# A change to a kernel

A Trainium2 kernel in raw Bass. Each change is traced through the code before it is run; then its result is given, and at the end why.

## The inputs

From the reference program:

~~~python
kernel_name = 'mk_seq_preln_d2_jaxref_r4_a6b921'
~~~

The reference program's inputs, by name, type and shape:

~~~text
L0_attn_X: float32 [2, 2048, 256]
L0_attn_Wq: float32 [256, 256]
L0_attn_Wv: float32 [256, 256]
L0_attn_q_norm_w: float32 [16, 16]
L0_attn_v_norm_w: float32 [16, 16]
L0_ffn_Wg: float32 [16, 256]
L0_ffn_bg: float32 [16]
L0_ffn_Wgu: float32 [16, 256, 512]
L0_ffn_bgu: float32 [16, 512]
L0_ffn_Wd: float32 [16, 256, 256]
L0_ffn_bd: float32 [16, 256]
L1_attn_w_down_q: float32 [128, 256]
L1_attn_w_down_kv: float32 [128, 256]
L1_attn_w_up_q: float32 [1024, 128]
L1_attn_w_up_k: float32 [1024, 128]
L1_attn_w_up_v: float32 [1024, 128]
L1_attn_w_out: float32 [256, 1024]
L1_attn_ln_scale: float32 [256]
L1_attn_ln_bias: float32 [256]
L1_ffn_gate_w: float32 [64, 256]
L1_ffn_w_gate: float32 [64, 192, 256]
L1_ffn_w_up: float32 [64, 192, 256]
L1_ffn_w_down: float32 [64, 256, 192]
~~~

## The kernel

This version passes the check below. Parts that the changes do not touch are left out, as marked.

~~~python
import numpy as np
import concourse.bass as bass
from concourse import mybir
from contextlib import ExitStack
F32 = mybir.dt.float32
F32R = mybir.dt.float32r
BF16 = mybir.dt.bfloat16
U32 = mybir.dt.uint32
ACT = mybir.ActivationFunctionType
ALU = mybir.AluOpType
X = mybir.AxisListType.X
B, L, D = 2, 2048, 256
T = B * L
P = 128
NT = T // P
# ... lines 16 to 18 left out
H, DH = 16, 64
PAIRS = B * H // 2
QB = 512
NQB = L // QB
KC = L // P
E0, K0, F0 = 16, 2, 256
E1, K1_, F1 = 64, 8, 192
CAP = 64
# ... lines 27 to 34 left out
def const_at(name):
    at = 0
# ... lines 37 to 70 left out
        self.eng, self.sem, self.base, self.n = eng, sem, 0, 0
# ... lines 72 to 76 left out
        self.base, self.n = base, 0
# ... lines 78 to 89 left out
def stand_alone(eng, turns):
    eng.sem_inc(turns, 1)
class Kernel:
# ... lines 93 to 95 left out
    def build(self):
        nc = self.nc
        self.x_acc = nc.dram_tensor("x_acc", (T, D), F32)
# ... lines 99 to 110 left out
        with ExitStack() as keep:
# ... lines 112 to 129 left out
            with ExitStack() as moe1:
                self.WR = 18
                self.sid = moe1.enter_context(nc.sbuf_tensor("sid", [P, E1 // 2], U32))
                self.sid_up = moe1.enter_context(nc.sbuf_tensor("sid_up", [CAP, E1 // 2], U32))
# ... lines 134 to 139 left out
    def const(self, name):
        a, b = const_at(name)
        return self.C[:, a:b]
    def scope(self, stage):
        ctx, nc = ExitStack(), self.nc
        sb = lambda name, shape, dt=F32: ctx.enter_context(nc.sbuf_tensor(f"{stage}_{name}", shape, dt))
        ps = lambda name, shape, dt=F32: ctx.enter_context(nc.psum_tensor(f"{stage}_{name}", shape, dt))
# ... lines 147 to 154 left out
    def linear_attention(self):
        nc, ins, x = self.nc, self.ins, self.x
        ctx, sb, ps, sem = self.scope("la")
        E, K, Q = E0, K0, NT // 4
# ... lines 159 to 161 left out
        with ctx:
# ... lines 163 to 167 left out
            mv1, mv2 = sb("mv1", [P, NT, 2]), sb("mv2", [P, NT, 2])
            std1, std2 = sb("std1", [P, NT]), sb("std2", [P, NT])
            rstd1, rstd2 = sb("rstd1", [P, NT]), sb("rstd2", [P, NT])
            nb1, nb2 = sb("nb1", [P, NT]), sb("nb2", [P, NT])
# ... lines 172 to 182 left out
            at = sb("at", [P, H0, P])
# ... lines 184 to 211 left out
            names = ["consts", "const_ready", "weights", "norms", "router", "biases", "fill_ready", "zero_ready", "zeroed", "filled",
                     "padded", "pq_ready", "fixed", "stat_ready", "mv1_ready", "std1_ready", "rstd1_ready", "nb1_ready",
                     "xn_ready", "tq_ready", "xnT_ready", "qv_ready", "sq_ready", "qc_ready", "ss_ready", "rt_ready",
# ... lines 215 to 221 stand in the diff
            ident, causal, iota = self.const("ident"), self.const("causal"), self.const("iota")[:, 0:E]
            blocks, parity = self.const("blocks"), self.const("parity")
            block = ctx.enter_context(nc.Block())
            BW = D
            room = at[0:E].rearrange("p h l -> p (h l)")
# ... lines 227 to 234 left out
            def tile(t):
                return 0 <= t < NT
            def kvs(t):
                return t - t // TB
            def sums(t):
# ... lines 240 to 244 left out
            def _(sp):
# ... lines 246 to 262 left out
                for acc in (self.x_odd, self.out_odd):
                    for n in range(0, NT, 8):
                        sp.dma_start(acc[:].rearrange("(n p) d -> p n d", p=P)[:, n:n + 8], xr[:]).then_inc(s["zeroed"], 16)
# ... lines 266 to 271 left out
                        .then_inc(s["experts_in"], 16)
                    sp.dma_start(self.wd0[:, e], ins["Wd"][e].rearrange("(c p) n -> p c n", p=P))\
                        .then_inc(s["experts_in"], 16)
# ... lines 275 to 294 stand in the diff
                pool.memset(self.eps[:, 0:1], LN_EPS).then_inc(s["const_ready"], 1)
                pool.memset(self.eps[:, 1:2], RMS_EPS).then_inc(s["const_ready"], 1)
                pool.memset(self.ones_bf[:], 1.0).then_inc(s["const_ready"], 1)
# ... lines 298 to 302 left out
                def normed(t):
# ... lines 304 to 308 left out
                    pool.tensor_tensor(qn[:, t % 3].rearrange("p (h d) -> p h d", d=D0),
                                       qc[:, t % 2, 0:D].rearrange("p (h d) -> p h d", d=D0),
                                       factor[:, 0:H0].broadcast_to([P, H0, D0]), ALU.mult).then_inc(s["qn_ready"], 1)
# ... lines 312 to 315 left out
                    pool.tensor_tensor(vn[:, t % RV, :, 0::2, :],
                                       qc[:, t % 2, D:].rearrange("p (g r d) -> p g r d", r=2, d=D0),
                                       factor.broadcast_to([P, H0 // 2, 2, D0]), ALU.mult).then_inc(s["vn_ready"], 1)
                def add_state(t):
# ... lines 320 to 322 left out
                    if t % TB > 1:
                        pool.wait_ge(s["state_ready"], sums(t))
                    pool.tensor_tensor(state[:, (t + 1) % 2], state[:, t % 2], kvm[:, t % 2], ALU.add)\
                        .then_inc(s["state_ready"], 1)
                def scatter(t):
# ... lines 328 to 330 left out
                    pool.wait_ge(s["staged"], q + 1)
# ... lines 332 to 343 left out
                for r in range(2):
                    pool.wait_ge(s[f"scat{r}"], 16 * K * NT // 2)
            @block.vector
            def _(dve):
                link = Chain(dve, s["own"])
                dve.memset(seen[:], 0.0).then_inc(s["seen_ready"], 1)
                dve.memset(onesf[:], 1.0).then_inc(s["fixed"], 1)
                dve.wait_ge(s["consts"], 16)
                dve.tensor_copy(self.tri[:], self.const("before")).then_inc(s["fixed"], 1)
                def measure(t, src_ready, mv, done):
                    own = stats[:, int(mv is mv2), t % 2]
                    dve.wait_ge(*src_ready)
                    if t > 1:
                        dve.wait_ge(done, t - 1)
                    link(dve.bn_stats(own, x[:, t]))
                    dve.bn_aggr(mv[:, t], own).then_inc(done, 1)
                def factors(q, mv, std, rstd, nb, name):
                    at4 = slice(4 * q, 4 * q + 4)
                    dve.wait_ge(s[f"std{name}_ready"], q + 1)
                    dve.reciprocal(rstd[:, at4], std[:, at4]).then_inc(s[f"rstd{name}_ready"], 1)
                    dve.wait_ge(s[f"rstd{name}_ready"], q + 1)
                    dve.scalar_tensor_tensor(nb[:, at4], mv[:, at4, 0], -1.0, rstd[:, at4], ALU.mult, ALU.mult)\
                        .then_inc(s[f"nb{name}_ready"], 1)
# ... lines 367 to 384 left out
                def update(t):
                    if t % TB != LAST:
                        dve.wait_ge(s["kv_ready"], kvs(t + 1))
                        if t > 1:
                            dve.wait_ge(s["state_ready"], sums(t - 1))
# ... lines 390 to 392 left out
                    dve.wait_ge(s["o_ready"], t + 1)
                    dve.tensor_tensor(x[:, t], ps_o[:, 0:D], x[:, t], ALU.add).then_inc(s["xa_ready"], 1)
                def logits(q):
# ... lines 396 to 398 left out
                    dve.tensor_tensor(lg[:], ps_l.rearrange("p (t e) -> p t e", t=4),
                                      bg[:].unsqueeze(1).broadcast_to([P, 4, E]), ALU.add).then_inc(s["lg_ready"], 1)
                def choose(q):
# ... lines 402 to 415 left out
                    with nc.allow_low_precision(reason="sums of one-hot rows: 0 or 1"):
                        dve.tensor_tensor(mask[:, q % 2], hot[:, :, 0], hot[:, :, 1], ALU.add).then_inc(s["mask_ready"], 1)
                def counted(q):
                    dve.wait_ge(s["pos_ready"], q + 1)
                    dve.tensor_tensor(hotp[:], hot[:], ps_p.rearrange("p (t e) -> p t e", t=4).unsqueeze(2)
                                      .broadcast_to([P, 4, K, E]), ALU.mult).then_inc(s["pos_read"], 1)
                def place(q):
                    with nc.allow_low_precision(reason="counts up to 32"):
                        link(dve.tensor_reduce(msum[:], mask[:, q % 2].rearrange("p t e -> p e t"), X, ALU.add))
                        dve.tensor_tensor(seen[:], seen[:], msum[:], ALU.add).then_inc(s["seen_ready"], 1)
                    dve.wait_ge(s["pos_read"], q + 1)
# ... lines 427 to 429 left out
                    dve.tensor_copy(entry[:, q % 2].bitcast(U32)[:, :, :, 0],
                                    self.const("token")[:, 4 * q:4 * q + 4].unsqueeze(2).broadcast_to([P, 4, K]))\
                        .then_inc(s["staged"], 1)
                def split_biases():
                    dve.wait_ge(s["biases"], 16)
                    part = Chain(dve, s["bias_split"])
                    part(dve.tensor_copy(bpart[:, 0], bsrc))
                    part(dve.tensor_tensor(brest, bsrc, bpart[:, 0], ALU.subtract))
                    part(dve.tensor_copy(bpart[:, 1], brest))
                    part(dve.tensor_tensor(bsrc, brest, bpart[:, 1], ALU.subtract))
# ... lines 440 to 445 stand in the diff
                        factors(0, mv1, std1, rstd1, nb1, "1")
                        dve.wait_ge(s["norms"], 16)
                        dve.tensor_tensor(pq[:], parity.unsqueeze(1).broadcast_to([P, DC, 2]),
                                          normw[:, :, 0:1].broadcast_to([P, DC, 2]), ALU.mult).then_inc(s["pq_ready"], 1)
                        link(dve.tensor_tensor(blocksw[:], blocks.unsqueeze(1).broadcast_to([P, DC, P]),
                                               normw[:, :, 0:1].broadcast_to([P, DC, P]), ALU.mult))
# ... lines 452 to 469 left out
                    if tile(i):
                        measure(i, (s["xa_ready"], i + 1), mv2, s["mv2_ready"])
                    t = i + 10
# ... lines 473 to 479 stand in the diff
                    if tile(j - 1) and (j - 1) % 4 == 3:
                        place((j - 1) // 4)
                dve.wait_ge(s["fixed"], 2)
                dve.wait_ge(s["cnt_ready"], 1)
                link(dve.tensor_scalar(cnt[:], ps_p[:, 0:E], float(P - 1), None, ALU.add))
# ... lines 485 to 506 left out
            def _(act):
# ... lines 508 to 520 left out
                def keys(t):
# ... lines 522 to 524 left out
                    act.activation(xnT[:, t % RT], ps_t[:, 0], ACT.Copy).then_inc(s["xnT_ready"], 1)
                def queries(t):
# ... lines 527 to 537 left out
                    act.activation(qf[:, t % 3], ps_t[:, 1].rearrange("p (c l) -> p c l", c=DC), ACT.Copy).then_inc(s["q_ready"], 1)
                def squares(t):
# ... lines 540 to 546 left out
                    act.activation(qc[:, t % 2], ps_qv[:], ACT.Copy).then_inc(s["qc_ready"], 1)
                def outputs(t):
                    act.wait_ge(s["oT_ready"], t + 1)
                    if t > 1:
                        act.wait_ge(s["o_ready"], t - 1)
# ... lines 552 to 599 left out
            def _(pe):
# ... lines 601 to 629 left out
                def keys(t):
# ... lines 631 to 746 left out
    def experts(self):
        nc = self.nc
        F, N = F0, ST0 + 1
# ... lines 750 to 753 left out
        ctx, sb, ps, sem = self.scope("ex")
        with ctx:
# ... lines 756 to 776 left out
            ident = self.const("ident")
# ... lines 778 to 872 left out
            def _(act):
# ... lines 874 to 893 left out
                def scaled(i):
# ... lines 895 to 944 left out
    def project(self):
        nc, ins = self.nc, self.ins
        ctx, sb, ps, sem = self.scope("pj")
        W = H * DH
        CH = 512
        NC = T // CH
        TC = CH // P
        QT = NT // 4
        G = W // (2 * P)
        RR = 4
        with ctx:
# ... lines 956 to 985 left out
            ident = self.const("ident")
            block = ctx.enter_context(nc.Block())
            down_at = (ps_c, ps_t)
            acc = self.x_acc[:].rearrange("(n p) d -> p n d", p=P)
# ... lines 990 to 993 left out
            def _(sp):
                def load(q):
                    part = slice(q * QT, (q + 1) * QT)
# ... lines 997 to 1001 left out
                for c in range(NC):
                    b, at = c * CH // L, slice(c * CH % L, c * CH % L + CH)
# ... lines 1004 to 1025 left out
            def _(dve):
                link = Chain(dve, s["own"])
                def statistics(q):
                    part, p = slice(q * QT, (q + 1) * QT), q % 2
# ... lines 1030 to 1057 left out
                def rotate(c, i):
                    n = c * 2 * G + i
                    at = slice(c * CH % L, c * CH % L + CH)
# ... lines 1061 to 1208 left out
    def softmax_attention(self):
        nc = self.nc
        SLOTS = NQB * KC // 2
        PER = SLOTS // NQB
        PAHEAD = PER + 5
        HEADS = B * H
# ... lines 1215 to 1220 stand in the diff
            k2 = [sb(f"k2_{i}", [P, L], F32R) for i in range(2)]
            q1 = [sb(f"q1_{i}", [P, L], F32R) for i in range(2)]
            q2 = [sb(f"q2_{i}", [P, L], F32R) for i in range(2)]
            qp = sb("qp", [P, L], F32R)
            raw = [sb(f"raw_{i}", [P, L], F32R) for i in range(2)]
# ... lines 1226 to 1253 stand in the diff
                    sp.dma_start(raw[hh][0:DH].bitcast(F32), self.qT[bass.ds(pr, 1), hh].squeeze(0)).then_inc(s[f"raw{hh}"], 16)
                    sp.dma_start(raw[hh][DH:P].bitcast(F32), self.kT[bass.ds(pr, 1), hh].squeeze(0)).then_inc(s[f"raw{hh}"], 16)
                def load_qk(pr, hh):
                    k = self.kT[bass.ds(pr, 1), hh].squeeze(0)
                    q = self.qT[bass.ds(pr, 1), hh].squeeze(0)
                    for dst, src in ((k1[hh][0:DH], k), (q1[hh][0:DH], q), (q1[hh][DH:P], q), (k2[hh][0:DH], k)):
                        sp.dma_start(dst.bitcast(F32), src).then_inc(s[f"kq{hh}"], 16)
                def low_parts(pr, hh, i):
                    sp.wait_ge(s["low_ready"], pr * (2 * NQB) + (hh * NQB + i + 1))
                    stand_alone(sp, s["turns"])
                    at = slice(i * QB, (i + 1) * QB)
                    for dst, src in ((k1[hh][DH:P, at], low[DH:P, i % 2]), (q2[hh][0:DH, at], low[0:DH, i % 2])):
                        sp.dma_start(dst.bitcast(F32), src.bitcast(F32)).then_inc(s[f"low{i % 2}"], 16)
                def load_v(pr, hh):
                    src = self.vT[bass.ds(pr, 1), :, :, hh * DH:(hh + 1) * DH].squeeze(0)
                    sp.dma_start(vf[:, hh], src).then_inc(s[f"v{hh}"], 16)
                def rows(pr, hh, qb):
                    sp.wait_ge(s["nm_ready"], pr * (2 * NQB) + (hh * NQB + qb + 1))
                    stand_alone(sp, s["turns"])
                    at = slice(qb * QB, (qb + 1) * QB)
# ... lines 1274 to 1285 stand in the diff
                        if not (first and hh == 0):
                            sp.wait_ge(s["s_full"], pr * (2 * SLOTS) + hh * SLOTS)
                            stand_alone(sp, s["turns"])
                        load_qk(*after)
                    for qb in range(NQB):
                        if qb > 0:
                            store_o(pr, hh, qb - 1)
                        elif hh == 1:
# ... lines 1294 to 1303 left out
                def ahead(pr, hh):
                    sp.wait_ge(s["u_full"], pr * (2 * SLOTS) + (hh + 1) * SLOTS)
# ... lines 1306 to 1319 left out
                for pr in range(1, PAIRS - 1):
                    for hh in range(2):
                        head(pr, hh, False, False)
                        ahead(pr, hh)
                        if pr * 2 + hh == H:
                            for ob in range(2):
                                sp.wait_ge(s[f"o{ob}_out"], 32 + 64 * H)
                            sp.dma_start(dn[:], self.heads_flat(self.den, 0)).then_inc(s["den"], 16)
                        if pr * 2 + hh == H + 2:
                            sp.wait_ge(s["recip"], 3)
                            for part, src in ((0, rh), (1, rl)):
                                sp.dma_start(self.heads_flat(self.rden[part], 0), src[:].bitcast(F32)).then_inc(s["rden"], 16)
                head(PAIRS - 1, 0, False, False)
                head(PAIRS - 1, 1, False, True)
                store_o(PAIRS - 1, 1, NQB - 1)
                for ob in range(2):
                    sp.wait_ge(s[f"o{ob}_out"], 32 + 32 * HEADS * NQB // 2)
                sp.wait_ge(s["rden"], 32)
# ... lines 1338 to 1400 stand in the diff
                    qb, i = j // PER, j % PER
                    dve.wait_ge(s["u_full"], base * SLOTS + (j + 1))
                    dve.tensor_reduce(mx[:, qb % 2, 2 * i:2 * i + 2], ps_u[:], X, ALU.max).then_inc(s["u_max"], 1)
                def stabilisers(base, hh, j):
                    qb = j // PER
                    dve.wait_ge(s["u_max"], base * SLOTS + (j + 1))
                    dve.tensor_reduce(mg[:], mx[:, qb % 2].rearrange("p (t k) -> p t k", k=4), X, ALU.max)\
                        .then_inc(s["mg_ready"], 1)
                    if not isinstance(base, int) or base > 0:
                        dve.wait_ge(s[f"row{qb}"], base * 32)
                    dve.wait_ge(s["mg_ready"], base * NQB + (qb + 1))
                    dve.tensor_scalar(nmh[:, qb], mg[:], -1.0, None, ALU.mult).then_inc(s["own"], 1)
                    dve.wait_ge(s["own"], base * NQB + (qb + 1))
# ... lines 1414 to 1422 stand in the diff
                    nxt = pr * 2 + (hh + 1)
                    for n in range(SLOTS):
                        if n + 1 < SLOTS or prepare:
                            low_part(g, n + 1)
                        i = n - 7
                        cutting = prepare and 0 <= i < 2 * NQB and i % 2 == 0
                        if cutting:
                            cut_low(nxt, 1 - hh, pr + hh, i // 2)
                        j = n + PAHEAD
                        if j < SLOTS:
# ... lines 1433 to 1440 stand in the diff
                            if j < SLOTS:
                                stabilisers(g, hh, j)
                            elif prepare:
                                stabilisers(nxt, 1 - hh, j - SLOTS)
                def reciprocals(step):
# ... lines 1446 to 1448 left out
                        return
                    dve.wait_ge(s["recip"], step)
                    if step == 1:
# ... lines 1452 to 1458 stand in the diff
                for j in range(PAHEAD):
                    maxima(0, 0, j)
                    if j % PER == PER - 1:
                        stabilisers(0, 0, j)
                low_part(0, 0)
                for pr in range(PAIRS - 1):
                    head(pr, 0, True)
                    head(pr, 1, True)
                head(PAIRS - 1, 0, True)
                head(PAIRS - 1, 1, False)
# ... lines 1469 to 1482 stand in the diff
                    if not isinstance(g, int) or g > 0:
                        act.wait_ge(s["u_full"], g * SLOTS + ((qb + 1) * PER - SLOTS))
                    at = slice(qb * QB, (qb + 1) * QB)
                    act.activation(qp[:, at].rearrange("d (t p) -> d t p", t=NQB),
                                   q1[hh][:, at].bitcast(F32).rearrange("d (p t) -> d t p", t=NQB), ACT.Copy)\
                        .then_inc(s["qp_ready"], 1)
                def pair(pr, last=False):
# ... lines 1490 to 1498 stand in the diff
                        if n % PER == 2 and n > PER:
                            output(pr * 2 + (n - PER) // SLOTS, (n - PER) % SLOTS // PER)
                        elif n == 2 and pr > 0:
                            output(pr * 2 - 1, NQB - 1)
                for qb in range(NQB):
                    gather_queries(0, 0, 0, qb)
                for pr in range(PAIRS):
                    pair(pr, pr == PAIRS - 1)
# ... lines 1507 to 1513 stand in the diff
                        pe.wait_ge(s[f"kq{hh}"], half * 64 + 64)
                        for b in range(2):
                            pe.wait_ge(s[f"low{b}"], base * 64 + 64)
                    if not isinstance(base, int) or base > 0 or j > 0:
                        pe.wait_ge(s["u_max"], base * SLOTS + j)
                    if i == 0:
                        pe.wait_ge(s["qp_ready"], base * NQB + qb + 1)
                    tile = qp[:, qb * QB + i // 2 * P:qb * QB + (i // 2 + 1) * P]
                    for w in range(2):
                        kb = i % 2 * 2 + w
                        m = pe.matmul(ps_u[:, w], tile, k1[hh][:, kb * QB:(kb + 1) * QB],
                                      start=True, stop=True)
                    m.then_inc(s["u_full"], 1)
                def scores(g, hh, half, n, j):
                    if n >= SLOTS:
# ... lines 1529 to 1535 stand in the diff
                    ks, qs = slice(c * P, (c + 1) * P), slice(qb * QB, (qb + 1) * QB)
                    out = ps_s[:, n % 2, j * QB:(j + 1) * QB]
                    pe.matmul(out, k1[hh][:, ks], q1[hh][:, qs], start=True, stop=False)
                    m = pe.matmul(out, k2[hh][0:MROW + 2, ks], q2[hh][0:MROW + 2, qs], start=False, stop=True)
                    if j == 1:
                        m.then_inc(s["s_full"], 1)
                def values(g, hh, n, j):
                    qb, c2 = n // PER, n % PER
# ... lines 1544 to 1561 stand in the diff
                        if n + 2 < SLOTS or prepare:
# ... lines 1563 to 1568 stand in the diff
                        elif prepare:
                            products(nxt, 1 - hh, pr + hh, j - SLOTS)
                        values(g, hh, n, 1)
# ... lines 1572 to 1575 left out
                        scores(0, 0, 0, n, j)
                for pr in range(PAIRS - 1):
                    head(pr, 0, True)
# ... lines 1579 to 1584 stand in the diff
        G = H // 2
        CH = 512
        NC = T // CH
# ... lines 1588 to 1591 left out
        K = K1_
        ROUNDS = CAP // 8
        with ctx:
# ... lines 1595 to 1628 left out
            ps_v = ps("ps_v", [P, CH])
# ... lines 1630 to 1634 left out
            ident = self.const("ident")
            block = ctx.enter_context(nc.Block())
            @block.sync
            def _(sp):
                def load(c):
                    b, at = c * CH // L, slice(c * CH % L, c * CH % L + CH)
                    sp.dma_start(oT[:, c % OB], self.o_dram[b * G:(b + 1) * G, :, at].rearrange("g p l -> p g l"))\
                        .then_inc(s[f"o{c % OB}"], 16)
                    for part in range(2):
                        sp.dma_start(rows[part * 2 * G:(part + 1) * 2 * G, c % OB].bitcast(F32),
                                     self.rden[part, b * 2 * G:(b + 1) * 2 * G, at]).then_inc(s[f"r{c % OB}"], 16)
# ... lines 1646 to 1700 left out
            def _(dve):
# ... lines 1702 to 1708 left out
                def add(c, t):
# ... lines 1710 to 1718 left out
                def factors(c):
                    dve.wait_ge(s["std_ready"], c + 1)
                    if c > 1:
                        dve.wait_ge(s["xn_ready"], (c - 1) * TC)
                    link(dve.reciprocal(rs[:, c % 2], std[:, c % 2]))
                    dve.scalar_tensor_tensor(nb[:, c % 2], mv[:, c % 2, :, 0], -1.0, rs[:, c % 2], ALU.mult, ALU.mult)\
                        .then_inc(s["ln_ready"], 1)
# ... lines 1726 to 1752 left out
                def rounds(p, ks):
                    dve.wait_ge(s["v_copied"], p + 1)
                    for k in ks:
                        at = slice(8 * k, 8 * k + 8)
# ... lines 1757 to 1768 left out
                dve.tensor_tensor(rl[:], rd[:], rh[:].bitcast(F32), ALU.subtract).then_inc(s["low_ready"], 1)
# ... lines 1770 to 1790 left out
                for k in range(ROUNDS):
                    at = slice(8 * k, 8 * k + 8)
# ... lines 1793 to 1798 left out
                N = E1 // 2
# ... lines 1800 to 1804 left out
            def _(act):
                def xn_tiles(c):
# ... lines 1807 to 1809 left out
                    for t in range(TC):
                        act.activation(xn[:, c % 2, t, 0:D], xs[:, c % 2, t], ACT.Identity, bias=nb[:, c % 2, t:t + 1],
                                       scale=rs[:, c % 2, t:t + 1]).then_inc(s["xn_ready"], 1)
# ... lines 1813 to 1908 left out
    def expert_pairs(self):
        nc = self.nc
        ctx, sb, ps, sem = self.scope("ep")
        N = E1 // 2
        F = F1
        FK = F1 // 2
        RING = 8
# ... lines 1916 to 1920 left out
        with ctx:
# ... lines 1922 to 1936 left out
            ident = self.const("ident")
# ... lines 1938 to 1944 left out
            def _(pool):
# ... lines 1946 to 1956 left out
                for i in range(N):
                    for h in range(2):
# ... lines 1959 to 1961 left out
                        to = (self.sid[0:CAP], self.sid_up[:])[h][:, i:i + 1]
# ... lines 1963 to 2019 left out
            def _(act):
# ... lines 2021 to 2034 left out
                for i in range(N):
# ... lines 2036 to 2047 left out
                    act.activation(y[halves[1], i % YR], ps_y[halves[1], i % 2, 0:D], ACT.Identity,
                                   scale=xg[halves[1], i % RING, D + N + i:D + N + i + 1]).then_inc(s["y1_ready"], 1)
# ... lines 2050 to 2068 left out
    def add_odd(self):
        nc = self.nc
        ctx, sb, ps, sem = self.scope("ao")
        QUARTERS = 4
        with ctx:
# ... lines 2074 to 2077 left out
            def part(q, of=None):
# ... lines 2079 to 2133 left out
~~~

## The check

Each version is built for the chip and then run in the instruction-level simulator with its race detector on. The run must end, and the outputs must be finite and agree with the reference within bounds. A version can fail by a data race, a semaphore race, a deadlock, NaN or inf, wrong values, a read of memory that it has not written, or a refusal by the build. The simulator fills memory that was never written with NaN and refuses most reads of bytes that still belong to an earlier tile.

## Change 1, to the kernel above

~~~diff
--- before.py
+++ after.py
@@ -215,7 +215,7 @@
                      "rr_ready", "qn_ready", "vn_ready", "q_ready", "a_ready", "at_ready", "oT_ready", "oTs_ready", "o_ready",
                      "xa_ready", "kv_ready", "kvm_ready", "state_ready", "mv2_ready", "std2_ready", "rstd2_ready",
                      "nb2_ready", "xr_ready", "t2_ready", "xrT_ready", "l_ready", "lg_ready", "own", "mask_ready",
-                     "pos_ready", "pos_read", "seen_ready", "staged", "scat0", "scat1", "cnt_ready", "x_out", "xr0_out", "xr1_out",
+                     "pos_ready", "pos_read", "seen_ready", "staged", "scat0", "scat1", "cnt_ready", "xa0_out", "xa1_out", "xr0_out", "xr1_out",
                      "bias_split", "bias_out", "experts_in"]
             names += [f"x{q}" for q in range(Q)]
             s = {n: sem(n) for n in names}
@@ -275,20 +275,22 @@
                 acc = self.x_acc[:].rearrange("(n p) d -> p n d", p=P)
                 rows = self.xn_dram[:].rearrange("(n p) d -> p n d", p=P)
                 def load_bias(q):
-                    sp.wait_ge(s["x_out"], 16 * (q + 1))
+                    sp.wait_ge(s[f"xa{q % 2}_out"], 16 * (q // 2 + 1))
                     for e in (2 * q, 2 * q + 1):
                         sp.dma_start(self.bgu0[:, e], ins["bgu"][e].partition_broadcast(P)).then_inc(s["experts_in"], 16)
                 for q in range(Q):
                     sp.wait_ge(s["xa_ready"], 4 * q + 4)
-                    sp.dma_start(acc[:, 4 * q:4 * q + 4], x[:, 4 * q:4 * q + 4]).then_inc(s["x_out"], 16)
+                    sp.dma_start(acc[:, 4 * q:4 * q + 4], x[:, 4 * q:4 * q + 4]).then_inc(s[f"xa{q % 2}_out"], 16)
                     sp.wait_ge(s["xr_ready"], 4 * q + 4)
                     sp.dma_start(rows[:, 4 * q:4 * q + 4], xr[:, q % 2 * 4:q % 2 * 4 + 4]).then_inc(s[f"xr{q % 2}_out"], 16)
-                    load_bias(q)
+                    if q > 0:
+                        load_bias(q - 1)
+                load_bias(Q - 1)
                 sp.wait_ge(s["bias_out"], 16)
                 sp.wait_ge(s["zeroed"], 16 * 2 * NT // 8)
                 sp.wait_ge(s["experts_in"], 48 * E)
-                sp.wait_ge(s["x_out"], 16 * Q)
                 for r in range(2):
+                    sp.wait_ge(s[f"xa{r}_out"], 16 * Q // 2)
                     sp.wait_ge(s[f"xr{r}_out"], 16 * Q // 2)
             @block.gpsimd
             def _(pool):
@@ -440,6 +442,8 @@
                     part(dve.tensor_copy(bpart[:, 2], bsrc))
                 for i in range(FIRST, END):
                     j = i - 8
+                    if i == NT:
+                        factors(Q - 1, mv2, std2, rstd2, nb2, "2")
                     if i == FIRST:
                         for t in range(4):
                             measure(t, (s["x0"], 16), mv1, s["mv1_ready"])
@@ -473,7 +477,7 @@
                     if tile(t) and t > 3 and t % 4 == 3:
                         factors(t // 4, mv1, std1, rstd1, nb1, "1")
                     t = i - 2
-                    if tile(t) and t % 4 == 3:
+                    if tile(t) and t % 4 == 3 and t < NT - 1:
                         factors(t // 4, mv2, std2, rstd2, nb2, "2")
                     if tile(j) and j % 4 == 3:
                         choose(j // 4)
@@ -1215,6 +1219,9 @@
         NP = 4
         MROW = DH
         KEEP = 0xFFFFF000
+        NX = 6
+        SUMS = 2 * PER - NX
+        TAIL = 4
         ctx, sb, ps, sem = self.scope("at")
         with ctx:
             k1 = [sb(f"k1_{i}", [P, L], F32R) for i in range(2)]
@@ -1226,28 +1233,39 @@
             cut = sb("cut", [P, 2, QB], U32)
             low = sb("low", [P, 2, QB], F32R)
             vf = sb("vf", [P, 2, KC, DH])
-            vh = sb("vh", [P, 2, KC, P], F32R)
-            vl = sb("vl", [P, 2, KC, P], F32R)
+            va = sb("va", [P, 2, KC, P], F32R)
+            vx = sb("vx", [P, 2, NX, P], F32R)
+            vl0 = sb("vl0", [P, 2, KC])
+            acc = sb("acc", [P, QB])
+            accr = sb("accr", [P, 2, QB], F32R)
+            first = sb("first", [P, P], F32R)
+            others = sb("others", [P, 1])
             mx = sb("mx", [P, 2, 2 * PER])
             mg = sb("mg", [P, NQB])
             nmh = sb("nmh", [P, NQB, NQB], F32R)
             nml = sb("nml", [P, NQB, NQB], F32R)
-            pf = sb("pf", [P, NP, 2 * QB])
             ph = sb("ph", [P, NP, 2 * QB], F32R)
             pl = sb("pl", [P, NP, 2 * QB], F32R)
             dn = sb("dn", [P, H * L // P])
             rd = sb("rd", [P, H * L // P])
             rh = sb("rh", [P, H * L // P], F32R)
             rl = sb("rl", [P, H * L // P], F32R)
-            o_st = sb("o_st", [DH + 1, 2, QB])
+            o_hi = sb("o_hi", [DH, 2, QB])
+            o_lo = sb("o_lo", [DH, 2, QB])
+            o_st = sb("o_st", [DH, 2, QB])
             ps_s = ps("ps_s", [P, 2, 2 * QB])
             ps_v = ps("ps_v", [P, 2, QB])
             ps_u = ps("ps_u", [P, 2, QB])
             names = ("turns raw0 raw1 kq0 kq1 v0 v1 fixed own cut_ready low_ready low0 low1 qp_ready u_full u_max mg_ready nm_ready "
-                     "row0 row1 row2 row3 s_full p_ready pl_ready pl2_ready vh_ready v_split pv_done "
+                     "row0 row1 row2 row3 s_full p_ready pf_ready pl_ready vh_ready v_split pv_done sums vl0_ready vx_ready fold_done o_added "
                      "o_ready o0_out o1_out den recip rden").split()
             s = {n: sem(n) for n in names}
             block = ctx.enter_context(nc.Block())
+            def own_product(c):
+                x = (c - (KC - 2 * NX + 1)) // 2
+                return x if c % 2 == 1 and x >= 0 else None
+            def sums_before(n):
+                return n // PER * SUMS + sum(own_product(c) is None for c in range(2 * (n % PER)))
             @block.sync
             def _(sp):
                 def load_raw(pr, hh):
@@ -1274,12 +1292,12 @@
                     for r, src in ((MROW, nmh), (MROW + 1, nml)):
                         sp.dma_start(q2[hh][r:r + 1, at].bitcast(F32), src[:, qb].bitcast(F32)).then_inc(s[f"row{qb}"], 16)
                 def store_o(pr, hh, qb):
-                    sp.wait_ge(s["o_ready"], pr * (2 * NQB) + (hh * NQB + qb + 3))
+                    sp.wait_ge(s["o_added"], pr * (2 * NQB) + (hh * NQB + qb + 1))
                     stand_alone(sp, s["turns"])
                     sp.dma_start(self.o_dram[bass.ds(pr, 1), hh * DH:(hh + 1) * DH, qb * QB:(qb + 1) * QB].squeeze(0),
                                  o_st[0:DH, qb % 2]).then_inc(s[f"o{qb % 2}_out"], 16)
                     sp.dma_start(self.den[bass.ds(pr, 1), hh, qb * QB:(qb + 1) * QB],
-                                 o_st[DH:DH + 1, qb % 2]).then_inc(s[f"o{qb % 2}_out"], 16)
+                                 o_lo[0:1, qb % 2]).then_inc(s[f"o{qb % 2}_out"], 16)
                 def head(pr, hh, first, last):
                     after = (pr + hh, 1 - hh)
                     if not last:
@@ -1338,63 +1356,111 @@
             @block.gpsimd
             def _(pool):
                 link = Chain(pool, s["fixed"])
-                link(pool.memset(vh[:, :, :, DH:].bitcast(F32), 1.0))
-                link(pool.memset(vl[:, :, :, DH:].bitcast(F32), 0.0))
+                link(pool.memset(va[:, :, :, DH:DH + 1].bitcast(F32), 1.0))
+                link(pool.memset(vx[:].bitcast(F32), 0.0))
+                link(pool.memset(first[:].bitcast(F32), 0.0))
+                link(pool.memset(first[:, 0:1].bitcast(F32), 1.0))
+                link(pool.tensor_scalar(others[:], self.const("ident")[:, 0:1], -1.0, 1.0, ALU.mult, ALU.add))
                 for i in range(2):
                     link(pool.memset(k2[i][MROW:MROW + 2, :].bitcast(F32), 1.0))
                 VQ = KC // NQB
                 def split_values(g, hh, half, i):
                     if i == 0:
                         pool.wait_ge(s[f"v{hh}"], half * 16 + 16)
-                        stand_alone(pool, s["turns"])
-                        if not isinstance(g, int) or g > 0:
+                        if g > 0:
                             pool.wait_ge(s["pv_done"], g * SLOTS + (NP - SLOTS))
-                            stand_alone(pool, s["turns"])
                     at = slice(i * VQ, (i + 1) * VQ)
-                    pool.tensor_copy(vh[:, hh, at, 0:DH], vf[:, hh, at]).then_inc(s["vh_ready"], 1)
+                    pool.tensor_copy(va[:, hh, at, 0:DH], vf[:, hh, at]).then_inc(s["vh_ready"], 1)
                 def low_values(g, hh, i):
                     pool.wait_ge(s["vh_ready"], g * NQB + (i + 1))
-                    stand_alone(pool, s["turns"])
                     at = slice(i * VQ, (i + 1) * VQ)
-                    pool.tensor_tensor(vl[:, hh, at, 0:DH], vf[:, hh, at], vh[:, hh, at, 0:DH].bitcast(F32), ALU.subtract)\
+                    pool.tensor_tensor(va[:, hh, at, DH + 1:], vf[:, hh, at, 1:], va[:, hh, at, 1:DH].bitcast(F32), ALU.subtract)\
                         .then_inc(s["v_split"], 1)
-                def low_part(g, n):
-                    pool.wait_ge(s["p_ready"], g * SLOTS + (n + 3))
-                    stand_alone(pool, s["turns"])
-                    at = slice(QB, 2 * QB)
-                    pool.tensor_tensor(pl[:, n % NP, at], pf[:, n % NP, at], ph[:, n % NP, at].bitcast(F32),
-                                       ALU.subtract).then_inc(s["pl2_ready"], 1)
+                def first_column(g, hh):
+                    if g > 1:
+                        pool.wait_ge(s["sums"], TAIL + (g - 1) * NQB * SUMS)
+                    pool.wait_ge(s["vh_ready"], g * NQB + NQB)
+                    pool.tensor_tensor(vl0[:, hh].unsqueeze(2), vf[:, hh, :, 0:1], va[:, hh, :, 0:1].bitcast(F32), ALU.subtract)\
+                        .then_inc(s["vl0_ready"], 1)
+                def own_products(g, hh):
+                    pool.wait_ge(s["vl0_ready"], g + 1)
+                    pool.tensor_copy(vx[:, hh, :, 0:1], vl0[:, hh, KC - 2 * NX + 1::2].unsqueeze(2)).then_inc(s["vx_ready"], 1)
+                def take_low(base, hh, i):
+                    pool.wait_ge(s["cut_ready"], base * NQB + (i + 1))
+                    pool.wait_ge(s[f"low{i % 2}"], base * 64 + 32 * (i // 2))
+                    pool.tensor_tensor(low[:, i % 2], raw[hh][:, i * QB:(i + 1) * QB].bitcast(F32),
+                                       cut[:, i % 2].bitcast(F32), ALU.subtract).then_inc(s["low_ready"], 1)
+                def first_sums(g, hh, n):
+                    qb, c2 = n // PER, n % PER
+                    if n == 0:
+                        pool.wait_ge(s["vl0_ready"], g + 1)
+                    pool.wait_ge(s["p_ready"], g * SLOTS + (n + 1))
+                    for j in range(2):
+                        c = 2 * c2 + j
+                        if own_product(c) is not None:
+                            continue
+                        p, low0 = ph[:, n % NP, j * QB:(j + 1) * QB].bitcast(F32), vl0[:, hh, c:c + 1]
+                        done = TAIL + g * NQB * SUMS + sums_before(n) + j
+                        if g > 0 or n > 0 or j > 0:
+                            pool.wait_ge(s["sums"], done)
+                        if c == 0:
+                            m = pool.tensor_scalar(acc[:], p, low0, None, ALU.mult)
+                        elif c < KC - 2:
+                            m = pool.scalar_tensor_tensor(acc[:], p, low0, acc[:], ALU.mult, ALU.add)
+                        else:
+                            if g * NQB + qb > 1:
+                                pool.wait_ge(s["fold_done"], g * NQB + qb - 1)
+                            m = pool.scalar_tensor_tensor(accr[:, qb % 2], p, low0, acc[:], ALU.mult, ALU.add)
+                        m.then_inc(s["sums"], 1)
+                def whole(g, qb):
+                    pool.wait_ge(s["o_ready"], 4 + 2 * (g * NQB + qb + 1))
+                    pool.scalar_tensor_tensor(o_st[:, qb % 2], o_lo[:, qb % 2], others[0:DH], o_hi[:, qb % 2], ALU.mult, ALU.add)\
+                        .then_inc(s["o_added"], 1)
                 def head(pr, hh, prepare):
                     g, nxt = pr * 2 + hh, pr * 2 + (hh + 1)
                     for n in range(SLOTS):
-                        if n + 1 < SLOTS or prepare:
-                            low_part(g, n + 1)
+                        first_sums(g, hh, n)
+                        if n % PER == 3 and g * NQB + n // PER > 0:
+                            whole((g * NQB + n // PER - 1) // NQB, (n // PER - 1) % NQB)
+                        if not prepare:
+                            continue
+                        i = n - 8
+                        if 0 <= i < 2 * NQB and i % 2 == 0:
+                            take_low(nxt, 1 - hh, i // 2)
                         i = n - SLOTS // 2
-                        if prepare and 0 <= i < 2 * NQB:
+                        if 0 <= i < 2 * NQB:
                             if i % 2 == 0:
                                 split_values(nxt, 1 - hh, pr + hh, i // 2)
                             else:
                                 low_values(nxt, 1 - hh, i // 2)
+                        if i == 2 * NQB:
+                            first_column(nxt, 1 - hh)
+                        if i == 2 * NQB + 1:
+                            own_products(nxt, 1 - hh)
                 for i in range(NQB):
                     split_values(0, 0, 0, i)
                     low_values(0, 0, i)
-                low_part(0, 0)
+                first_column(0, 0)
+                own_products(0, 0)
                 for pr in range(PAIRS - 1):
                     head(pr, 0, True)
                     head(pr, 1, True)
                 head(PAIRS - 1, 0, True)
                 head(PAIRS - 1, 1, False)
+                whole(HEADS - 1, NQB - 1)
             @block.vector
             def _(dve):
                 def cut_low(base, hh, half, i):
                     if i == 0:
                         dve.wait_ge(s[f"raw{hh}"], half * 32 + 32)
+                    if base > 0:
+                        dve.wait_ge(s["low_ready"], base * NQB + (i - 1))
                     dve.tensor_scalar(cut[:, i % 2], raw[hh][:, i * QB:(i + 1) * QB].bitcast(U32), KEEP, None,
                                       ALU.bitwise_and).then_inc(s["cut_ready"], 1)
                 def take_low(base, hh, i):
                     dve.wait_ge(s["cut_ready"], base * NQB + (i + 1))
-                    if i > 1 or not isinstance(base, int) or base > 0:
-                        dve.wait_ge(s[f"low{i % 2}"], base * 64 + 32 * (i // 2))
+                    if i > 1:
+                        dve.wait_ge(s[f"low{i % 2}"], 32 * (i // 2))
                     dve.tensor_tensor(low[:, i % 2], raw[hh][:, i * QB:(i + 1) * QB].bitcast(F32),
                                       cut[:, i % 2].bitcast(F32), ALU.subtract).then_inc(s["low_ready"], 1)
                 def maxima(base, hh, j):
@@ -1414,9 +1480,11 @@
                     dve.scalar_tensor_tensor(nml[:, qb], mg[:], -1.0, nmh[:, qb].bitcast(F32), ALU.mult, ALU.subtract)\
                         .then_inc(s["nm_ready"], 1)
                 def low_part(g, n):
-                    dve.wait_ge(s["p_ready"], g * SLOTS + (n + 3))
-                    at = slice(0, QB)
-                    dve.tensor_tensor(pl[:, n % NP, at], pf[:, n % NP, at], ph[:, n % NP, at].bitcast(F32), ALU.subtract)\
+                    dve.wait_ge(s["p_ready"], g * SLOTS + (n + 1))
+                    dve.wait_ge(s["pf_ready"], g * SLOTS + (n + 1))
+                    if n >= NP or not isinstance(g, int) or g > 0:
+                        dve.wait_ge(s["pv_done"], g * SLOTS + (n + 1))
+                    dve.tensor_tensor(pl[:, n % NP], ps_s[:, n % 2], ph[:, n % NP].bitcast(F32), ALU.subtract)\
                         .then_inc(s["pl_ready"], 1)
                 def head(pr, hh, prepare):
                     g = pr * 2 + hh
@@ -1433,8 +1501,6 @@
                             maxima(g, hh, j)
                         elif prepare:
                             maxima(nxt, 1 - hh, j - SLOTS)
-                        if cutting:
-                            take_low(nxt, 1 - hh, i // 2)
                         if g == H + 1 and n in (20, 22, 24):
                             reciprocals((n - 20) // 2)
                         if j % PER == PER - 1:
@@ -1452,7 +1518,7 @@
                         dve.tensor_copy(rh[:], rd[:]).then_inc(s["recip"], 1)
                     else:
                         dve.tensor_tensor(rl[:], rd[:], rh[:].bitcast(F32), ALU.subtract).then_inc(s["recip"], 1)
-                dve.wait_ge(s["fixed"], 4)
+                dve.wait_ge(s["fixed"], 7)
                 for i in range(NQB):
                     cut_low(0, 0, 0, i)
                     take_low(0, 0, i)
@@ -1469,14 +1535,15 @@
             @block.scalar
             def _(act):
                 act.sem_inc(s["pv_done"], NP)
-                act.sem_inc(s["p_ready"], 2)
-                act.sem_inc(s["o_ready"], 2)
+                act.sem_inc(s["sums"], TAIL)
+                act.sem_inc(s["o_ready"], 4)
                 act.sem_inc(s["o0_out"], 32)
                 act.sem_inc(s["o1_out"], 32)
                 def output(g, qb):
-                    act.wait_ge(s["pv_done"], g * SLOTS + ((qb + 1) * PER + NP))
+                    act.wait_ge(s["fold_done"], g * NQB + qb + 1)
                     act.wait_ge(s[f"o{qb % 2}_out"], g * 64 + (32 * (qb // 2) + 32))
-                    act.activation(o_st[:, qb % 2], ps_v[0:DH + 1, qb % 2], ACT.Copy).then_inc(s["o_ready"], 1)
+                    act.activation(o_hi[:, qb % 2], ps_v[0:DH, qb % 2], ACT.Copy).then_inc(s["o_ready"], 1)
+                    act.activation(o_lo[:, qb % 2], ps_v[DH:P, qb % 2], ACT.Copy).then_inc(s["o_ready"], 1)
                 def gather_queries(g, hh, half, qb):
                     if qb == 0:
                         act.wait_ge(s[f"kq{hh}"], half * 64 + 64)
@@ -1490,9 +1557,12 @@
                     for n in range(2 * SLOTS):
                         act.wait_ge(s["s_full"], pr * (2 * SLOTS) + (n + 1))
                         act.wait_ge(s["pv_done"], pr * (2 * SLOTS) + (n + 1))
-                        act.activation(pf[:, n % NP], ps_s[:, n % 2], ACT.Exp, scale=DH ** -0.5)
+                        act.wait_ge(s["sums"], TAIL + pr * (2 * NQB * SUMS) + sums_before(n - NP + 1))
                         act.activation(ph[:, n % NP], ps_s[:, n % 2], ACT.Exp, scale=DH ** -0.5)\
                             .then_inc(s["p_ready"], 1)
+                        act.wait_ge(s["p_ready"], pr * (2 * SLOTS) + (n + 1))
+                        act.activation(ps_s[:, n % 2], ps_s[:, n % 2], ACT.Exp, scale=DH ** -0.5)\
+                            .then_inc(s["pf_ready"], 1)
                         if n % PER == PER - 2 and not (last and n >= SLOTS):
                             hh, qb = n // SLOTS, n % SLOTS // PER
                             gather_queries(pr * 2 + (hh + 1), 1 - hh, pr + hh, qb)
@@ -1507,7 +1577,7 @@
                 output(HEADS - 1, NQB - 1)
             @block.tensor
             def _(pe):
-                pe.wait_ge(s["fixed"], 4)
+                pe.wait_ge(s["fixed"], 7)
                 def products(base, hh, half, j):
                     qb, i = j // PER, j % PER
                     if j == 0:
@@ -1529,7 +1599,8 @@
                         g, half, hh, n = g + 1, half + hh, 1 - hh, n - SLOTS
                     qb, c2 = n // PER, n % PER
                     if j == 0:
-                        pe.wait_ge(s["p_ready"], g * SLOTS + (n + 1))
+                        if g > 0 or n > 1:
+                            pe.wait_ge(s["pl_ready"], g * SLOTS + (n - 1))
                         if c2 == 0:
                             pe.wait_ge(s[f"row{qb}"], g * 32 + 32)
                     c = 2 * c2 + j
@@ -1544,18 +1615,21 @@
                     if j == 0:
                         if n == 0:
                             pe.wait_ge(s["v_split"], g * NQB + NQB)
+                            pe.wait_ge(s["vx_ready"], g + 1)
                         if c2 == 0:
-                            pe.wait_ge(s["o_ready"], g * NQB + (qb + 1))
+                            pe.wait_ge(s["o_ready"], 2 * (g * NQB + (qb + 1)))
                         pe.wait_ge(s["pl_ready"], g * SLOTS + (n + 1))
-                    else:
-                        pe.wait_ge(s["pl2_ready"], g * SLOTS + (n + 1))
                     c = 2 * c2 + j
                     out, keys = ps_v[:, qb % 2], slice(j * QB, (j + 1) * QB)
-                    pe.matmul(out, vh[:, hh, c], ph[:, n % NP, keys], start=c == 0, stop=False)
-                    pe.matmul(out, vl[:, hh, c], ph[:, n % NP, keys], start=False, stop=False)
-                    m = pe.matmul(out, vh[:, hh, c], pl[:, n % NP, keys], start=False, stop=c == KC - 1)
+                    pe.matmul(out, va[:, hh, c], ph[:, n % NP, keys], start=c == 0, stop=False)
+                    m = pe.matmul(out, va[:, hh, c], pl[:, n % NP, keys], start=False, stop=False)
+                    if own_product(c) is not None:
+                        m = pe.matmul(out, vx[:, hh, own_product(c)], ph[:, n % NP, keys], start=False, stop=False)
                     if j == 1:
                         m.then_inc(s["pv_done"], 1)
+                def fold(block_):
+                    pe.wait_ge(s["sums"], TAIL + (block_ + 1) * SUMS)
+                    pe.matmul(ps_v[:, block_ % 2], first[:], accr[:, block_ % 2], start=False, stop=True).then_inc(s["fold_done"], 1)
                 def head(pr, hh, prepare):
                     g, nxt = pr * 2 + hh, pr * 2 + (hh + 1)
                     for n in range(SLOTS):
@@ -1563,6 +1637,8 @@
                             scores(g, hh, pr, n + 2, 0)
                             scores(g, hh, pr, n + 2, 1)
                         values(g, hh, n, 0)
+                        if n % PER == 0 and g * NQB + n // PER > 0:
+                            fold(g * NQB + n // PER - 1)
                         j = n + PAHEAD
                         if j < SLOTS:
                             products(g, hh, pr, j)
@@ -1579,6 +1655,7 @@
                     head(pr, 1, True)
                 head(PAIRS - 1, 0, True)
                 head(PAIRS - 1, 1, False)
+                fold(HEADS * NQB - 1)
     def output_projection(self):
         nc, ins = self.nc, self.ins
         ctx, sb, ps, sem = self.scope("op")
~~~

### Trace

1. Hunks in order.
- Linear attention: `x_out` becomes `xa0_out`/`xa1_out`, and `load_bias` moves one quarter later. The last `factors(Q - 1, mv2, ...)` moves from i=33 to i=32.
- Attention constants: NX=6, SUMS=10, TAIL=4.
- Buffers: `vh`, `vl`, `pf` go. `va`, `vx`, `vl0`, `acc`, `accr`, `first`, `others`, `o_hi`, `o_lo` come.
- SP: `store_o` waits `o_added`; the denominator comes from `o_lo[0:1]`.
- Pool: new memsets, value splitting, `take_low`, `first_sums`, `whole`.
- DVE: a full-width `low_part` reads `ps_s`; `cut_low` gains a wait.
- ACT: exp to `ph`, then exp in place in `ps_s`; two copies per output.
- PE: new waits, `va`/`vx` products, `fold`.

2. Output DMAs. Q=8, so each parity gets four DMAs, and the final wait 16*8//2=64 matches. Can two quarters of one parity be in flight together? At q=2, `load_bias(1)` waits `xa1_out` ≥ 16 before q=3 issues on `xa1_out`. At q=7, `load_bias(6)` waits `xa0_out` ≥ 64, and `load_bias(7)` then waits `xa1_out` ≥ 64. Experts 0..15 are all loaded.

3. Moved `factors`. It waits `std2_ready` ≥ 8, which needs `mv2` of tiles 28..31. `measure(31)` is issued at i=31, before the wait at i=32. The guard `t < NT - 1` drops the old call, so `nb2_ready` still gets eight increments. ACT's exact order there is left out; no printed line makes its quarter-7 std depend on DVE work at i=32.

4. Space. Removed: 16384*3 = 49152 bytes per partition. Added: 16384+6144+128+2048+4096+512+4+4096+4096 = 37508. The stage shrinks. PSUM keeps 4+2+2 banks.

5. Sum schedule. KC=16, so `own_product(c)` is (c-5)//2 for odd c≥5: c=5,7,...,15 give 0..5. Others: 0,1,2,3,4,6,8,10,12,14, ten of them, which is SUMS. c=0 initialises `acc`, c=14 writes `accr`. Do negative arguments break `sums_before`? For -3: -10 plus 7 = -3, so the wait is 1; -2 and -1 give 2 and 3; slot 3 gives 4. ACT's own `sem_inc` of 4 meets them. At n=4, the wait is 4+2=6, exactly slot 0's two sums. At n=63 the argument is 60, so slot 59 is finished before `ph[3]` is rewritten. The Pool increment follows `p_ready` ≥ 1, itself after ACT's seed.

6. Scores in PSUM. ACT reads `ps_s[n % 2]` into `ph`, waits its own `p_ready`, then rewrites `ps_s` in fp32 and signals `pf_ready`. DVE waits both and reads one PSUM and one SBUF input; the Trainium skill's PSUM page allows one PSUM tensor input to VectorE. Could PE overwrite that bank early? `scores` for slot n waits `pl_ready` ≥ g*32+n-1, hence `low_part(n-2)`. Slots 0 and 1 of head 0 have no predecessor. `pl` reuse waits `pv_done` ≥ n+1 with seed 4, so slot n-4 is consumed.

7. Value layout. `va` columns 0..63 are high values, 64 is ones, 65..127 are low parts of dimensions 1..63. Widths agree: 63, 63, 63. Dimension 0's low part comes from `vx` for six tiles (`vl0[..., 5::2]`, six elements) and from `accr` for ten. `first` has ones in column 0, so `fold` adds the partition sum to row 0. Does the denominator leak into the result? `others[0]` = 1-1 = 0, the rest 1, so row 0 of `o_lo` drops out and is stored alone as the denominator. Every byte of `va` and `vx` is written before use. The `fixed` links count 5+2=7, as both waits say.

8. PSUM accumulation. `fold(B-1)` runs after the first `values` of block B has started. Does B's `start=True` clear bits of B-1? Each `ps_v[:, b]` is 512 fp32, one whole bank, and the blocks alternate banks. The skill's PSUM page confines the clear to the output's bank, so the fold adds. Block B waits `o_ready` ≥ 2(B+1); with seed 4 that means both copies of B-2 are finished. ACT's copy waits `fold_done` ≥ B+1, so PE is off that bank.

9. Output buffers. `output(B)` waits `o{B%2}_out`: seed 32, then 32 per stored block, so for B=2 it needs 64. That implies block 0's DMAs, which followed `o_added`, hence Pool's read of `o_hi`/`o_lo`. `whole(B)` waits 4+2(B+1), after that same output, closing `o_st`. The final `whole(31, 3)` matches the last output and fold.

10. Pool reuse. `accr` waits `fold_done` ≥ B-1, block B-2. `vl0` waits all sums through head g-2. `vx` has no direct wait, but the earlier `split_values` on Pool waits `pv_done` ≥ 32g-28, whose last increment follows every `vx` matmul of head g-2. `vf` gains late reads by `first_column`. The reload code is partly left out; `ahead` waits `u_full` through head g, reached at PE slot 18, after `fold` of that head's block 0, which needs sums and `vl0_ready`. The late reads are ordered.

11. `take_low` move. `cut_low` waits `low_ready` ≥ 4*base+i-1, so the cut slot's previous reader is finished. Pool waits `cut_ready` and the DMAs of the low slot. For base=1, DVE's four earlier increments precede head 0's products through SP's low DMAs, so the two producers do not mix.

12. Deadlock. PE's fold at slot 8 needs Pool slot 7, which needs ACT slot 7, which needs PE scores issued in slot 5 and sums through slot 3. ACT's output at slot 10 needs that fold, and Pool's `whole` at slot 11 needs that output. Pool's `take_low` for i=2 at slot 12 needs SP's first low DMA; `store_o` of block 0 needs only Pool slot 11. SP's exact order is partly left out, but the one-slot delay leaves this acyclic. At block changes between heads, ACT's n=34 maps back to block 3.

13. Operands. Pool touches no PSUM. ACT copies PSUM partitions 64..127 to SBUF 0..63, and both starts are multiples of 32. The Trainium skill does not say whether GpSimd takes `scalar_tensor_tensor`; this remains an uncertainty, not a finding.

14. Forecast: no fault follows. The riskiest new access is DVE reading the in-place exp in `ps_s` before PE refills it, closed by `pe.wait_ge(s["pl_ready"], g * SLOTS + (n - 1))`. The residual risk is in SP's unseen order and Pool's instruction legality.

Verdict before the run: it passes the check (chance of passing: 80 in 100).

### Result

The version was refused by the build.

~~~text
ValueError: I-19397: Engine Pool is invalid for TensorScalarPtr instruction. Must be DVE. A scalar_tensor_tensor runs only on the Vector engine (DVE), and the compiler refuses the program. Use nc.vector.scalar_tensor_tensor
  line 1356, in softmax_attention: @block.gpsimd
  line 1446, in _: head(pr, 0, True)
  line 1422, in head: first_sums(g, hh, n)
  line 1409, in first_sums: m = pool.scalar_tensor_tensor(acc[:], p, low0, acc[:], ALU.mult, ALU.add)
~~~

## Trying a fix

The message says that Pool is invalid for a `scalar_tensor_tensor`, which must run on DVE. Its chain ends at line 1409, in `first_sums`: at n = 0, j = 0 the code takes `pool.tensor_scalar`, which passed that point, and at c = 1 it reaches the refused multiply-add. Change 1 added it, with two more on Pool: the `accr` line and the one in `whole`. A repair that stays on Pool can supply the same product and sum in instructions that Pool takes: `tensor_scalar`, then `tensor_tensor`, with a completion wait between them. Moving the work to DVE would also move the `sums` and `o_added` increments to another engine's order. The sums need a buffer for the product; `whole` can keep its product in `o_st`, since `o_lo` row 0 must survive as the denominator.

~~~diff
--- before.py
+++ after.py
@@ -1239,4 +1239,5 @@
             acc = sb("acc", [P, QB])
             accr = sb("accr", [P, 2, QB], F32R)
+            scaled = sb("scaled", [P, QB])
             first = sb("first", [P, P], F32R)
             others = sb("others", [P, 1])
@@ -1258,5 +1259,5 @@
             ps_u = ps("ps_u", [P, 2, QB])
             names = ("turns raw0 raw1 kq0 kq1 v0 v1 fixed own cut_ready low_ready low0 low1 qp_ready u_full u_max mg_ready nm_ready "
-                     "row0 row1 row2 row3 s_full p_ready pf_ready pl_ready vh_ready v_split pv_done sums vl0_ready vx_ready fold_done o_added "
+                     "row0 row1 row2 row3 s_full p_ready pf_ready pl_ready vh_ready v_split pv_done sums vl0_ready vx_ready fold_done o_added scaled_ready "
                      "o_ready o0_out o1_out den recip rden").split()
             s = {n: sem(n) for n in names}
@@ -1357,4 +1358,5 @@
             def _(pool):
                 link = Chain(pool, s["fixed"])
+                product = Chain(pool, s["scaled_ready"])
                 link(pool.memset(va[:, :, :, DH:DH + 1].bitcast(F32), 1.0))
                 link(pool.memset(vx[:].bitcast(F32), 0.0))
@@ -1407,13 +1409,16 @@
                             m = pool.tensor_scalar(acc[:], p, low0, None, ALU.mult)
                         elif c < KC - 2:
-                            m = pool.scalar_tensor_tensor(acc[:], p, low0, acc[:], ALU.mult, ALU.add)
+                            product(pool.tensor_scalar(scaled[:], p, low0, None, ALU.mult))
+                            m = pool.tensor_tensor(acc[:], scaled[:], acc[:], ALU.add)
                         else:
                             if g * NQB + qb > 1:
                                 pool.wait_ge(s["fold_done"], g * NQB + qb - 1)
-                            m = pool.scalar_tensor_tensor(accr[:, qb % 2], p, low0, acc[:], ALU.mult, ALU.add)
+                            product(pool.tensor_scalar(scaled[:], p, low0, None, ALU.mult))
+                            m = pool.tensor_tensor(accr[:, qb % 2], scaled[:], acc[:], ALU.add)
                         m.then_inc(s["sums"], 1)
                 def whole(g, qb):
                     pool.wait_ge(s["o_ready"], 4 + 2 * (g * NQB + qb + 1))
-                    pool.scalar_tensor_tensor(o_st[:, qb % 2], o_lo[:, qb % 2], others[0:DH], o_hi[:, qb % 2], ALU.mult, ALU.add)\
+                    product(pool.tensor_scalar(o_st[:, qb % 2], o_lo[:, qb % 2], others[0:DH], None, ALU.mult))
+                    pool.tensor_tensor(o_st[:, qb % 2], o_st[:, qb % 2], o_hi[:, qb % 2], ALU.add)\
                         .then_inc(s["o_added"], 1)
                 def head(pr, hh, prepare):
~~~

No printed Pool line keeps the refused operation. Each write of `scaled` follows a wait on `sums` that covers the previous sum, and `product` orders each product before its add. `sums` and `o_added` keep their counts. The new buffer takes 2048 bytes of the 11644 freed, and one semaphore is added. The main risks are `Chain`, whose body is left out and likely waits after each call, and a second fault in this large change that the refusal hid. Chance of passing: 74 in 100.

The patched version passed the check.

The run confirms that the build takes the split form at all three places and that the check passes; the patched version was not run on a chip. The patch cures the fault for the check and keeps the change. It gives up the single-instruction form and adds a wait between each product and its add. The wait rests on `Chain`, whose body is left out; no run tested a hunk alone. DVE was another place for the fused calls.

## Why change 1 failed

The rule comes from the build itself: a `scalar_tensor_tensor` runs only on the Vector engine, whatever its shapes, memory and waits. Before the change, the printed Pool lines kept within it: they subtracted the low parts with `tensor_tensor`, and the printed fused calls stood on `dve`.

On a chip. The build refuses this version, so no program exists and nothing reaches a chip.

The trace in hindsight. Step 13 met the place and left it open, as "an uncertainty, not a finding", and step 14 forecast a pass with "Pool's instruction legality" as residual risk. Steps 5, 9 and 10 counted semaphores around these calls without settling whether the engine takes them.

The printed code gave a warning, though not the rule. Every `scalar_tensor_tensor` printed in the passing kernel is on `dve`, as in `factors` and the `nml` line. Its printed Pool compute calls are `memset`, `tensor_copy` and `tensor_tensor`. The Trainium skill's VectorE page lists `scalar_tensor_tensor` among the Vector instructions whose operands it discusses. Three new uses on a new engine deserved more weight than "residual risk".

The byte totals of step 4 and the sum schedule of step 5 hold. The patched version keeps that schedule, and its new buffer fits in the space that step 4 counted as freed.

To carry over. When a change puts an instruction on an engine where the kernel has not used it, check that the engine takes exactly that instruction before tracing its semaphores: the build takes `scalar_tensor_tensor` only on DVE, while the patched version runs `tensor_scalar` and `tensor_tensor` on Pool.
